# A change to a kernel

A Trainium2 kernel in raw Bass. Each change is traced through the code before it is run; then its result is given, and at the end why.

## The inputs

From the reference program:

~~~python
kernel_name = 'mk_recurrent_d1_jaxref_r2_ae2d22'
~~~

The reference program's inputs, by name, type and shape:

~~~text
L0_attn_x: float32 [4, 1024, 1024]
L0_attn_wq: float32 [1024, 1024]
L0_attn_wk: float32 [256, 1024]
L0_attn_wv: float32 [256, 1024]
L0_attn_wo: float32 [1024, 1024]
L0_ffn_in_gamma: float32 [1024]
L0_ffn_in_beta: float32 [1024]
L0_ffn_agg_w: float32 [1024, 1024]
L0_ffn_agg_b: float32 [1024]
L0_ffn_pn_gamma: float32 [1024]
L0_ffn_pn_beta: float32 [1024]
L0_ffn_d1_w: float32 [1024, 4096]
L0_ffn_d1_b: float32 [4096]
L0_ffn_d2_w: float32 [4096, 1024]
L0_ffn_d2_b: float32 [1024]
L0_ffn_bc_w: float32 [1024, 1024]
L0_ffn_bc_b: float32 [1024]
L0_ffn_gate_w: float32 [1024, 1024]
L0_ffn_gate_b: float32 [1024]
L0_ffn_out_gamma: float32 [1024]
L0_ffn_out_beta: float32 [1024]
~~~

## The kernel

This version passes the check below. Parts that the changes do not touch are left out, as marked.

~~~python
from contextlib import ExitStack
import numpy as np
import concourse.bass as bass
from concourse import mybir
F32 = mybir.dt.float32
F32R = mybir.dt.float32r
BF16 = mybir.dt.bfloat16
ALU = mybir.AluOpType
ACT = mybir.ActivationFunctionType
AX = mybir.AxisListType
P = 128
B, T, D = 4, 1024, 1024
H, KV, HD = 32, 8, 32
REP = H // KV
FF = 4096
STEPS = 4
KT = D // P
NT = T // P
HALF = T // 2
EO = HD // 2
PAIRS = H // 8
GROUPS = B * KV
CH = FF // D
SCALE = HD ** -0.5
NEG = -1.0e30
EPS_X, EPS_F = 1e-5, 1e-6
def f32(ap):
    return ap.bitcast(F32)
# ... lines 29 to 35 left out
PROB_W = [1280, 3328]
ST = score_units(0) + score_units(1)
NST = len(ST)
HALF_ST = len(score_units(0))
LAST_UNIT = {(half, j): u for u, (half, j, _) in enumerate(ST)}
# ... lines 41 to 46 left out
MX = max_units()
NMX = len(MX)
MX_HALF = sum(1 for i, _, _ in MX if i < 4)
PLAN_TEXT = """
# ... lines 51 to 88 left out
PLAN = group_plan()
PV_ORDER = [e[1:] for slot in PLAN for e in slot if e[0] == "pv"]
NPV = len(PV_ORDER)
CARRIED = [(1, 6), (1, 7)]
ACT_PLAN = [[e for e in PLAN[u] if e[0] == "mt"] + [e for e in (PLAN[u - 1] if u else []) if e[0] != "mt"]
            for u in range(NST)]
MX_LATE = 20
NADD = 7
TRN = 7
SQUARE = 32
SPREAD = HALF // SQUARE
A0 = 6
def build_kernel(nc, x, wqT, wkT, wvT, woT, in_g, in_b, agg_w, agg_b, pn_g, pn_b, d1_w, d1_b, d2_w, d2_b,
                 bc_b, gate_w, gate_b, out_g, out_b, rope_c, rope_s, pick, out):
    def dram(name, shape, dt):
        return nc.dram_tensor(name, shape, dt, kind="Internal").ap()
# ... lines 105 to 109 left out
    with ExitStack() as outer:
        def osb(name, shape, dt):
            return outer.enter_context(nc.sbuf_tensor(name, shape, dt))
# ... lines 113 to 133 left out
def project_phase(nc, x, wqT, wkT, wvT, in_g, in_b, rope_c, rope_s, xt_d, q_d, k_d, v_d,
                  ident, ident16, mask_q, mask_k, mhalf, xlt, shared, qs0, ks0):
    NB = 2 * B
    NP = PAIRS + 1
    QK = PAIRS * 256
    WN = QK + 256 + KV * HD
    with ExitStack() as ctx:
        def sb(name, shape, dt):
            return ctx.enter_context(nc.sbuf_tensor(name, shape, dt))
        def ps(name, shape, dt):
            return ctx.enter_context(nc.psum_tensor(name, shape, dt))
        def sem(name):
            return ctx.enter_context(nc.semaphore(name))
        w1 = sb("w1", [P, KT, WN], F32R)
        w2 = sb("w2", [P, KT, WN], F32R)
        xin = sb("xin", [P, 4, D], F32)
        xt = [[shared[:, p], sb(f"xt{p}1", [P, KT, HALF], F32R)[:]] for p in range(2)]
        cs = sb("cs", [P, 2, T], F32)
        rt = sb("rt", [P, 4, HALF], F32)
# ... lines 153 to 158 left out
        rstd = sb("rstd", [P, 4], F32)
        xl, gl, bl = (xin[0:B, r, :] for r in range(3))
        lst, lmv, lve, lrs = bst[0:B, 0, :, :], mv[0:B, 0, :], ve[0:B, 0:1], rstd[0:B, 0:1]
        tr = [ps(f"tr{i}", [P, HALF], F32) for i in range(2)]
        eo = [ps(f"eo{i}", [P, 2, HALF], F32) for i in range(2)]
        pv = [ps(f"pv{i}", [P, 512], F32) for i in range(2)]
        const_ready = sem("p_const")
        w_in, w1_done, w2_done = [sem(f"p_w_in{i}") for i in range(4)], sem("p_w1"), sem("p_w2")
        cs_in = sem("p_cs_in")
        x_in, stats_done, rstd_done, xn_done = sem("p_x_in"), sem("p_stats"), sem("p_rstd"), sem("p_xn")
        stat_link, issue = sem("p_link"), sem("p_issue")
        tr_done, x1_done, x2_done = sem("p_tr"), sem("p_x1"), sem("p_x2")
        xt_out = [sem(f"p_xt_out{i}") for i in range(2)]
        pair_done, mul_done, rope_done = sem("p_pair"), sem("p_mul"), sem("p_rope")
        r1_done, r2_done, r_out = sem("p_r1"), sem("p_r2"), sem("p_r_out")
        v_done, vo_done, v_out = sem("p_v"), sem("p_vo"), sem("p_v_out")
        first_in = sem("p_first_in")
# ... lines 176 to 183 left out
        NW = len(wst)
        parts = ((0, QK), (QK, WN))
        srcs = [(wqT, 0, 0, QK), (wkT, 1, 0, 256), (wvT, 1, 256, KV * HD)]
        def x_block(n):
            return x[bass.ds(n * HALF, HALF)].rearrange("(t p) d -> p t d", p=P)
        @block.sync
        def _(sp):
            sp.dma_start(xin[:], x_block(0)).then_inc(x_in, 16)
            for k in range(KT):
                if k >= NW:
                    sp.wait_ge(w2_done, k - NW + 1)
                for src, place, c0, w in srcs:
                    sp.dma_start(wst[k % NW][place][:, c0:c0 + w], src[k * P:(k + 1) * P, :]).then_inc(w_in[k % NW], 16)
            sp.wait_ge(w2_done, KT)
            sp.dma_start(cs[:, 0, :], rope_c).then_inc(cs_in, 16)
            sp.dma_start(cs[:, 1, :], rope_s).then_inc(cs_in, 16)
            sp.wait_ge(tr_done, KT)
            sp.dma_start(xin[:], x_block(1)).then_inc(x_in, 16)
            def first_group():
                for p0, np_, part in ((0, 2 * HD, slice(0, 2)), (2 * HD, HD, slice(0, 1))):
                    sp.dma_start(f32(ks0[p0:p0 + np_]), k_d[0, part].rearrange("r e (f g) t -> (r e f) g t", g=KV)
                                 [:, 0, :]).then_inc(first_in, 16)
                for h in range(2):
                    for p0, part in ((0, 0), (HD, 0), (2 * HD, 1)):
                        sp.dma_start(f32(qs0[p0:p0 + HD, h]), q_d[0, part].rearrange("e (f g) t -> (e f) g t", g=2 * REP)
                                     [:, 0:REP, h * HALF:(h + 1) * HALF]).then_inc(first_in, 16)
            def turn(b, final):
                for half in range(2):
                    n = 2 * b + half
                    sp.wait_ge(x2_done, KT * n + KT)
                    for p in range(2):
                        sp.dma_start(xt_d[bass.ds(b, 1), p, :, :, half * HALF:(half + 1) * HALF]
                                     .rearrange("a p k t -> (a p) k t"), f32(xt[p][half])).then_inc(xt_out[half], 16)
                    if final and half:
                        sp.wait_ge(tr_done, KT * NB)
                        sp.dma_start(xl, x.rearrange("(b t) d -> b t d", b=B)[:, T - 1, :]).then_inc(xl_in, 16)
                        for dst, v in ((gl, in_g), (bl, in_b)):
                            sp.dma_start(dst, v.partition_broadcast(B)).then_inc(gb_in, 16)
                        sp.wait_ge(xt_out[0], 32 * B + 1)
                        sp.wait_ge(v_done, 4 * (NB - 1))
                        sp.wait_ge(r_out, 32 * NP * (NB - 1) + 1)
                        first_group()
                    for q in range(NP):
                        sp.wait_ge(r2_done, NP * n + q + 2)
                        dst, blk = (q_d, b * PAIRS + q) if q < PAIRS else (k_d, b)
                        for part, r in enumerate((r1, r2)):
                            sp.dma_start(dst[bass.ds(blk, 1), part, :, :, half * HALF:(half + 1) * HALF]
                                         .rearrange("a e p t -> (a p) e t"), f32(r[:])).then_inc(r_out, 16)
                    if not final:
                        sp.wait_ge(tr_done, KT * n + 2 * KT)
                        sp.dma_start(xin[:], x_block(n + 2)).then_inc(x_in, 16)
                    sp.wait_ge(vo_done, 4 * n + 4 + 2)
                    sp.dma_start(v_d[bass.ds(b * KV, KV), :, half * 4:half * 4 + 4, :].rearrange("g p t d -> p g (t d)"),
                                 vo[:].rearrange("p g t d -> p g (t d)")).then_inc(v_out, 16)
            with sp.Fori(0, B - 1) as b:
                turn(b, False)
            turn(B - 1, True)
            sp.wait_ge(x_in, 16 * NB)
            for i in range(2):
                sp.wait_ge(xt_out[i], 32 * B + 1)
            sp.wait_ge(v_out, 16 * NB + 1)
            sp.wait_ge(r_out, 32 * NP * NB + 1)
            sp.wait_ge(first_in, 16 * 8)
        @block.gpsimd
        def _(pool):
            nc.gpsimd.memset(mhalf[:], -0.5).then_inc(const_ready, 1)
            nc.gpsimd.memset(ident[:], 0.0).then_inc(const_ready, 1)
            nc.gpsimd.memset(mask_q[:], 0.0).then_inc(const_ready, 1)
            nc.gpsimd.memset(mask_k[:], 0.0).then_inc(const_ready, 1)
            pool.wait_ge(const_ready, 4)
            nc.gpsimd.affine_select(out=ident[:], in_=ident[:], compare_op=ALU.not_equal, fill=1.0, base=0,
                                    pattern=[[-1, P]], channel_multiplier=1).then_inc(const_ready, 1)
            nc.gpsimd.affine_select(out=mask_q[:, T - P:T], in_=mask_q[:, T - P:T], compare_op=ALU.is_ge, fill=NEG, base=0,
                                    pattern=[[-1, P]], channel_multiplier=1).then_inc(const_ready, 1)
            nc.gpsimd.affine_select(out=mask_k[:], in_=mask_k[:], compare_op=ALU.is_ge, fill=NEG, base=0,
                                    pattern=[[1, P]], channel_multiplier=-1).then_inc(const_ready, 1)
            pool.wait_ge(const_ready, 7)
            nc.gpsimd.tensor_copy(ident16[:], ident[:]).then_inc(const_ready, 1)
            def rstd_of(n):
                pool.wait_ge(stats_done, n + 1)
                nc.gpsimd.tensor_tensor(rstd[:], ve[:], mhalf[:], ALU.pow).then_inc(rstd_done, 1)
            rstd_of(0)
            def turn(b, final):
                for half in range(2):
                    n = 2 * b + half
                    if not (final and half):
                        rstd_of(n + 1)
                    for q in range(NP):
                        pool.wait_ge(r1_done, NP * n + q + 1)
                        nc.gpsimd.tensor_tensor(r2[:], rt[:, 0:2, :], f32(r1[:]), ALU.subtract).then_inc(r2_done, 1)
                        if final and half and q == 1:
                            for k in range(2):
                                pool.wait_ge(l_ve, k + 1)
                                nc.gpsimd.tensor_tensor(lrs, lve, mhalf[0:B, 0:1], ALU.pow).then_inc(l_rs, 1)
            with pool.Fori(0, B - 1) as b:
                turn(b, False)
            turn(B - 1, True)
        @block.scalar
        def _(act):
            def round_x(m, par, k):
                act.wait_ge(tr_done, KT * m + k + 1)
                nc.scalar.activation(xt[0][par][:, k, :], tr[k % 2][:], ACT.Copy).then_inc(x1_done, 1)
            for k in range(KT):
                act.wait_ge(w_in[k % NW], 48 * (k // NW + 1))
                for place, (c0, c1) in enumerate(parts):
                    last = nc.scalar.activation(w1[:, k, c0:c1], wst[k % NW][place], ACT.Copy)
                last.then_inc(w1_done, 1)
                round_x(0, 0, k)
            def turn(b, final):
                for half in range(2):
                    n = 2 * b + half
                    for q in range(NP):
                        for k in x_tiles(q, final and half):
                            if k == 0 and half == 0:
                                act.wait_ge(xt_out[1], 32 * b + 1)
                            elif k == 0:
                                act.wait_ge(xt_out[0], 32 * b + 33)
                            round_x(n + 1, 1 - half, k)
                        act.wait_ge(rope_done, NP * n + q + 1)
                        act.wait_ge(r_out, 32 * (NP * n + q) + 1)
                        nc.scalar.activation(r1[:], rt[:, 0:2, :], ACT.Copy).then_inc(r1_done, 1)
                    for t in range(4):
                        act.wait_ge(v_done, 4 * n + t + 1)
                        if t == 0:
                            act.wait_ge(v_out, 16 * n + 1)
                        nc.scalar.activation(vo[:, :, t, :], pv[t % 2][:, 0:KV * HD]
                                             .rearrange("p (g d) -> p g d", g=KV), ACT.Copy).then_inc(vo_done, 1)
                        for k in x_tiles(NP + t, final and half):
                            round_x(n + 1, 1 - half, k)
            with act.Fori(0, B - 1) as b:
                turn(b, False)
            turn(B - 1, True)
        @block.vector
        def _(dve):
            for w, v in ((r_out, 1), (xt_out[0], 1), (xt_out[1], 1), (v_out, 1), (r2_done, 1),
                         (mul_done, 2), (vo_done, 2)):
                dve.sem_inc(w, v)
            def statistics(m):
                dve.wait_ge(x_in, 16 * (m + 1))
                for t in range(4):
                    for c in range(2):
                        last = nc.vector.bn_stats(bst[:, t, c, :], xin[:, t, c * 512:(c + 1) * 512])
                last.then_inc(stat_link, 1)
                dve.wait_ge(stat_link, 2 * m + 1)
                dve.sem_inc(issue, 1)
                for t in range(4):
                    last = nc.vector.bn_aggr(mv[:, t, :], bst[:, t].rearrange("p a b -> p (a b)"))
                last.then_inc(stat_link, 1)
                dve.wait_ge(stat_link, 2 * m + 2)
                nc.vector.tensor_scalar(ve[:], mv[:, :, 1], EPS_X, None, ALU.add).then_inc(stats_done, 1)
            def normalise(m):
                dve.wait_ge(rstd_done, m + 1)
                for t in range(4):
                    nc.vector.tensor_scalar(xin[:, t, :], xin[:, t, :], mv[:, t, 0:1], rstd[:, t:t + 1],
                                            ALU.subtract, ALU.mult).then_inc(xn_done, 1)
            def rest_x(m, par, k):
                dve.wait_ge(x1_done, KT * m + k + 1)
                nc.vector.tensor_tensor(xt[1][par][:, k, :], tr[k % 2][:], f32(xt[0][par][:, k, :]),
                                        ALU.subtract).then_inc(x2_done, 1)
            def last_tokens():
                links = {"n": 0}
                def link(ins):
                    links["n"] += 1
                    ins.then_inc(l_link, 1)
                    dve.wait_ge(l_link, links["n"])
                dve.wait_ge(xl_in, 16)
                for k, eps in enumerate((EPS_X, EPS_F)):
                    for c in range(2):
                        last = nc.vector.bn_stats(lst[:, c, :], xl[:, c * 512:(c + 1) * 512])
                    link(last)
                    link(nc.vector.bn_aggr(lmv, lst.rearrange("p a b -> p (a b)")))
                    nc.vector.tensor_scalar(lve, lmv[:, 1:2], eps, None, ALU.add).then_inc(l_ve, 1)
                    dve.wait_ge(l_rs, k + 1)
                    link(nc.vector.tensor_scalar(xl, xl, lmv[:, 0:1], lrs, ALU.subtract, ALU.mult))
                dve.wait_ge(gb_in, 32)
                link(nc.vector.tensor_tensor(xl, xl, gl, ALU.mult))
                nc.vector.tensor_tensor(xl, xl, bl, ALU.add).then_inc(xl_done, 1)
            statistics(0)
            normalise(0)
            for k in range(KT):
                dve.wait_ge(w1_done, k + 1)
                for place, (c0, c1) in enumerate(parts):
                    last = nc.vector.tensor_tensor(w2[:, k, c0:c1], wst[k % NW][place], f32(w1[:, k, c0:c1]), ALU.subtract)
                last.then_inc(w2_done, 1)
                rest_x(0, 0, k)
            dve.wait_ge(cs_in, 32)
            def turn(b, final):
                for half in range(2):
                    n = 2 * b + half
                    tok = slice(half * HALF, (half + 1) * HALF)
                    for q in range(NP):
                        if q == 1 and not (final and half):
                            normalise(n + 1)
                        for k in x_tiles(q, final and half):
                            rest_x(n + 1, 1 - half, k)
                        bank = eo[(half + q) % 2]
                        dve.wait_ge(pair_done, NP * n + q + 1)
                        dve.wait_ge(r2_done, NP * n + q + 1)
                        for o, e, s in ((0, 0, 0), (1, 0, 1), (2, 1, 1), (3, 1, 0)):
                            last = nc.vector.tensor_tensor(rt[:, o, :], bank[:, e, :], cs[:, s, tok], ALU.mult)
                        last.then_inc(mul_done, 1)
                        dve.wait_ge(mul_done, NP * n + q + 3)
                        nc.vector.tensor_tensor(rt[:, 0, :], rt[:, 0, :], rt[:, 2, :], ALU.subtract)
                        nc.vector.tensor_tensor(rt[:, 1, :], rt[:, 1, :], rt[:, 3, :], ALU.add).then_inc(rope_done, 1)
                        if q == 0 and not (final and half):
                            statistics(n + 1)
                        if q == 1 and final and half:
                            last_tokens()
                        if q == 3 and final and half:
                            dve.wait_ge(xlt_full, 1)
                            nc.vector.tensor_copy(xlt[:], tr[0][:, 0:KT * B].rearrange("p (k r) -> p k r", r=B)).then_inc(xlt_done, 1)
                    for t in range(4):
                        for k in x_tiles(NP + t, final and half):
                            rest_x(n + 1, 1 - half, k)
            with dve.Fori(0, B - 1) as b:
                turn(b, False)
            turn(B - 1, True)
        @block.tensor
        def _(pe):
            def transpose_x(m, k, first=False):
                if k == 0:
                    pe.wait_ge(xn_done, 4 * m + 4)
                if not (first and k < 2):
                    pe.wait_ge(x2_done, KT * m + k - 1)
                for t in range(4):
                    last = nc.tensor.transpose(tr[k % 2][:, t * P:(t + 1) * P], xin[:, t, k * P:(k + 1) * P], ident[:])
                last.then_inc(tr_done, 1)
            def product(out, lhs, rhs):
                parts = [(0, 0), (0, 1), (1, 0)]
                for k in range(KT):
                    for a, c in parts:
                        last = nc.tensor.matmul(out, lhs[a](k), rhs[c](k), start=(k == 0 and (a, c) == (0, 0)),
                                                stop=(k == KT - 1 and (a, c) == (1, 0)))
                return last
            ws = (w1, w2)
            pe.wait_ge(const_ready, 8)
            for k in range(KT):
                transpose_x(0, k, first=True)
            pe.wait_ge(w2_done, KT)
            def turn(b, final):
                for half in range(2):
                    n = 2 * b + half
                    xs = [lambda k, p=p: xt[p][half][:, k, :] for p in range(2)]
                    pe.wait_ge(x2_done, KT * n + KT)
                    for q in range(NP):
                        bank = eo[(half + q) % 2]
                        pe.wait_ge(mul_done, NP * n + q + 1)
                        for e in range(2):
                            c0 = q * 256 + e * P
                            last = product(bank[:, e, :], [lambda k, w=w: w[:, k, c0:c0 + P] for w in ws], xs)
                            if e == 1:
                                last.then_inc(pair_done, 1)
                            for k in x_tiles(q, final and half)[e:e + 1]:
                                transpose_x(n + 1, k)
                        if q == 3 and final and half:
                            pe.wait_ge(xl_done, 1)
                            for k in range(KT):
                                last = nc.tensor.transpose(tr[0][:, k * B:(k + 1) * B], xl[:, k * P:(k + 1) * P], ident[0:B, 0:B])
                            last.then_inc(xlt_full, 1)
                    for t in range(4):
                        pe.wait_ge(vo_done, 4 * n + t + 1)
                        last = product(pv[t % 2][:, 0:KV * HD],
                                       [lambda k, p=p: xt[p][half][:, k, t * P:(t + 1) * P] for p in range(2)],
                                       [lambda k, w=w: w[:, k, QK + 256:WN] for w in ws])
                        last.then_inc(v_done, 1)
                        for k in x_tiles(NP + t, final and half):
                            transpose_x(n + 1, k)
            with pe.Fori(0, B - 1) as b:
                turn(b, False)
            turn(B - 1, True)
X_TR = [[], [], [0, 1], [2, 3], [4, 5], [6], [7], [], []]
def x_tiles(step, last_block):
    return [] if last_block else X_TR[step]
def attention_phase(nc, agg_w, agg_b, pn_g, pn_b, d1_w, d1_b, d2_w, d2_b, bc_b, pick,
                    q_d, k_d, v_d, y_d, ident, ident16, mask_q, mask_k, mhalf, bcast, xlt,
                    gate_w, xt_d, wch, xa, qs0, ks):
    QR = 3 * HD
    with ExitStack() as ctx:
        def sb(name, shape, dt):
            return ctx.enter_context(nc.sbuf_tensor(name, shape, dt))
        def ps(name, shape, dt):
            return ctx.enter_context(nc.psum_tensor(name, shape, dt))
        def sem(name):
            return ctx.enter_context(nc.semaphore(name))
# ... lines 468 to 524 left out
        TR_STEP = NT * TRN + 2
        def trb(s, c, par):
            return TR0 + s * TR_STEP + (2 * c + par) * TRN
        uses = [{"fa": 0, ("mt", 1): 1, "fb": 2, "ft": 3, ("ss", 1): 4, ("ss", 0): 5, ("mt", 0): 6},
                {"fa": 0, ("mt", 1): 1, "fb": 2, "ft": 3, ("ss", 1): 4, "l0": 5, ("ss", 0): 6, "l1": 7, ("mt", 0): 8},
                {"fa": 0, ("mt", 1): 1, "fb": 2, "ft": 3, ("ss", 1): 4, ("ss", 0): 5, "ga": 6, "gb": 7}]
        def turns(engine, turn):
            for s in range(STEPS):
                with engine.Fori(0, CH - 1) as c:
                    for par in range(2):
                        turn(s, c, par, uses[0])
                for par in range(2):
                    if s < STEPS - 1:
# ... lines 538 to 542 left out
        LAST = trb(STEPS - 1, CH - 1, 1) + len(uses[2])
        @block.sync
        def _(sp):
# ... lines 546 to 590 left out
            load_q(0, 1, 0)
            def turn(s, c, par, use, left=3):
                it = s * CH + c
                n = it * 2 + par
                nxt = 1 - par
                tb = trb(s, c, par)
                if left > 1:
                    sp.wait_ge(st_done, NST * n + 1)
                    load_k(nxt, n + 1)
                    load_q(1, nxt, it + par)
                    sp.wait_ge(pv_done, products((1, 7), n))
                    load_v(nxt, n + 1)
                sp.wait_ge(tr_free, tb + use[("mt", 1)] + 2)
                move_mt(1, par)
                cn = (c + par) % CH
                cw = (cn + CH * ((it + 1) // (STEPS * CH))) % (CH + 1)
                sp.wait_ge(tr_full, tb + use["fa"] + 1)
                load_w(0, d2_chunk(c) if par == 0 else d1_chunk(cw))
                if left > 2:
                    sp.wait_ge(st_done, NST * n + HALF_ST + 1)
                    load_q(0, par, it + 1)
                sp.wait_ge(tr_full, tb + use["fb"] + 1)
                load_w(1, d2_chunk(c) if par == 0 else d1_chunk(cw))
                if par == 1 and left > 1:
                    sp.wait_ge(hp_done, it + 1)
                    sp.dma_start(b1c[:], d1_b[bass.ds(cn, 1)].rearrange("a p k -> (a p) k")).then_inc(b1_in, 16)
                if left == 1:
                    sp.wait_ge(tr_full, tb + use[("ss", 0)] + 1)
                    sp.dma_start(picks, pick).then_inc(c_in, 16)
                    sp.wait_ge(tr_full, tb + use["ga"] + 1)
                    load_w(0, whole(gate_w))
                sp.wait_ge(yn_done, 2 * n + 3)
                store_y(1, n)
                if left == 1:
                    sp.wait_ge(tr_full, tb + use["gb"] + 1)
                    load_w(1, whole(gate_w))
                if left > 1:
                    sp.wait_ge(tr_free, tb + use[("mt", 0)] + 2)
                    move_mt(0, nxt)
                sp.wait_ge(yn_done, 2 * n + 4)
                store_y(0, n + 1)
# ... lines 632 to 644 left out
        def _(pool):
# ... lines 646 to 670 left out
            def normalise(half, n):
                pool.wait_ge(ys_done, 2 * n + 3 - half)
                pool.wait_ge(rc_done, 2 * n + 2 - half)
                nc.gpsimd.tensor_tensor(ys[half][:], ys[half][:], rinv[half][:], ALU.mult).then_inc(yn_done, 1)
            def late_additions(n):
                for k, j in enumerate((5, 6, 7)):
# ... lines 677 to 679 left out
                    nc.gpsimd.tensor_tensor(acc[:, :, c0:HALF], acc[:, :, c0:HALF], pr[1][:, :, at:at + HALF - c0],
                                            ALU.add).then_inc(add_done, 1)
            def turn(s, c, par, use, left=3):
                n = (s * CH + c) * 2 + par
                tb = trb(s, c, par)
                late_additions(n)
                pool.wait_ge(tr_full, tb)
                for j in (1, 2, 3):
                    at, c0 = prob_piece(0, j)
                    if j > 1:
                        pool.wait_ge(add0_done, 3 * n + j - 1)
                    pool.wait_ge(act_done, NST * n + LAST_UNIT[(0, j)] + 1 + A0)
                    other = pr[0][:, :, P:HALF] if j == 1 else acc0[:, :, c0 - P:HALF - P]
                    nc.gpsimd.tensor_tensor(acc0[:, :, c0 - P:HALF - P], other, pr[0][:, :, at:at + HALF - c0],
                                            ALU.add).then_inc(add0_done, 1)
                for j in (1, 2, 3, 4):
                    at = prob_piece(1, j)[0]
                    if j == 1:
                        pool.wait_ge(tr_full, tb + use[("ss", 1)] + 1)
                    else:
                        pool.wait_ge(add_done, NADD * n + 3 + j)
                    pool.wait_ge(act_done, NST * n + LAST_UNIT[(1, j)] + 1 + A0)
                    other = pr[1][:, :, 0:HALF] if j == 1 else acc[:]
                    nc.gpsimd.tensor_tensor(acc[:], other, pr[1][:, :, at:at + HALF], ALU.add).then_inc(add_done, 1)
                    if j == 1:
                        normalise(1, n)
                    if j == 2:
                        normalise(0, n)
                        if "l1" in use:
                            ln_pool(s + 1, tb + use["l1"])
# ... lines 710 to 717 left out
        def _(act):
            def copy_burst(tu):
                act.wait_ge(tr_full, tu + 1)
                nc.scalar.activation(fsb[:], trp[:], ACT.Copy).then_inc(tr_free, 1)
            def max_rows(half, tu):
                act.wait_ge(tr_full, tu + 1)
                nc.scalar.activation(mt[half][:], trp[0:REP * 4, 0:P], ACT.Copy).then_inc(tr_free, 1)
            def copy_y(half, k, pieces):
                act.wait_ge(pv_done, pieces)
                act.wait_ge(y_out[half], 16 * k + 1)
                nc.scalar.activation(ys[half][:], yp[:], ACT.Copy).then_inc(ys_done, 1)
            def squares(tu):
                act.wait_ge(tr_free, tu + 2)
                nc.scalar.activation(sq[:], cen[:], ACT.Square).then_inc(sq_done, 1)
            max_rows(0, 1)
            copy_burst(2)
            squares(5)
            def turn(s, c, par, use, left=3):
                it = s * CH + c
                n = it * 2 + par
                tb = trb(s, c, par)
                for u, (half, j, i) in enumerate(ST):
                    act.wait_ge(st_done, NST * n + u + 2)
                    if u == 0:
                        act.wait_ge(tr_full, tb)
                    if u == HALF_ST:
                        act.wait_ge(pv_done, NPV * n + 1)
                        act.wait_ge(add_done, NADD * n + 1)
                    if u == LAST_UNIT[(1, 4)] + 1:
                        act.wait_ge(tr_full, tb + use[("ss", 1)] + 1)
                    at, c0 = prob_piece(half, j)
                    at += i * P - half * HALF - c0
                    nc.scalar.activation(pr[half][:, :, at:at + P], stp[u % 2][:].rearrange("p (h t) -> p h t", h=REP),
                                         ACT.Exp, scale=SCALE).then_inc(act_done, 1)
                    for e in ACT_PLAN[u]:
                        if e[0] == "fc":
                            copy_burst(tb + use["fa"])
                        elif e[0] == "cy":
                            copy_y(e[1], n, products((1, 7) if e[1] else (0, 3), n))
                        elif e[0] == "gc":
                            if "ga" in use:
                                copy_burst(tb + use["ga"])
                        elif e[0] == "mt":
                            if e not in use:
                                continue
                            if e[1] == 0:
                                act.wait_ge(m_in[par], (it + 1) * 16)
                            elif par == 1:
                                act.wait_ge(m_in[2], (it + 1) * 16)
                            else:
                                act.wait_ge(st_done, n * NST + 1)
                            max_rows(e[1], tb + use[e])
                        elif e[0] == "lc" and "l0" in use:
                            squares(tb + use["l0"])
                        elif e[0] == "ge" and par == 0:
                            act.wait_ge(hp_done, it + 1)
                            nc.scalar.activation(h_in[:, :, 0:B], hpre[:], ACT.Gelu).then_inc(h_done, 1)
            turns(act, turn)
            copy_y(1, GROUPS, products((1, 7), GROUPS))
        @block.vector
        def _(dve):
            links = {"n": 0}
            def link(ins, base):
                links["n"] += 1
                ins.then_inc(link_s, 1)
                dve.wait_ge(link_s, base + links["n"])
# ... lines 784 to 850 left out
            BASE = links["n"]
            def turn(s, c, par, use, left=3):
                it = s * CH + c
                base = it * LINKS_TURN + s * LINKS_STEP + BASE
                if par == 0:
                    links["n"] = 0
                n = it * 2 + par
                tb = trb(s, c, par)
                for slot in PLAN:
                    for e in slot:
                        if e[0] == "mx":
                            ahead = e[1] < MX_LATE
                            if ahead and left == 1:
                                continue
                            row_max(e[1], (n + ahead) * NMX + e[1], 1 - par if ahead else par)
                        elif e[0] == "rc":
                            reciprocals(e[1], n, tb + use[("ss", e[1])])
                        elif e[0] == "fs":
                            add_burst(tb + use["fb"])
                        elif e[0] == "ft":
                            tu = tb + use["ft"]
                            if par == 0:
                                dve.wait_ge(b1_in, (it + 1) * 16)
                                chunk_out(tu, hpre[:], base, bc(b1c[:], B)).then_inc(tr_free, 1)
                                dve.wait_ge(tr_free, tu + 2)
                                dve.sem_inc(hp_done, 1)
                            else:
                                chunk_out(tu, th, base, th).then_inc(tr_free, 1)
                                dve.wait_ge(tr_free, tu + 2)
                                if left == 1:
                                    dve.sem_inc(t_done, 1)
                        elif e[0] == "pk" and left == 1:
                            dve.wait_ge(pick_done, e[1] + 1)
                            nc.vector.tensor_copy(bcast[:, e[1], :], mxp[e[1] % 2][:]).then_inc(bcast_done, 1)
                        elif e[0] == "gs" and "gb" in use:
                            add_burst(tb + use["gb"])
                            dve.wait_ge(tr_free, tb + use["gb"] + 2)
                            nc.vector.tensor_tensor(fsb[:], fsb[:], fbias[:], ALU.add).then_inc(t_done, 1)
                        elif e[0] == "ls" and "l0" in use:
                            layernorm_sum()
                        elif e[0] == "lc" and "l0" in use:
                            layernorm_centre(tb + use["l0"])
                        elif e[0] == "lq" and "l1" in use:
                            layernorm_squares(s + 1)
                        elif e[0] == "lv" and "l1" in use:
                            layernorm_var(tb + use["l1"])
                if par == 1:
                    assert links["n"] == LINKS_TURN + ("l0" in use) * LINKS_STEP, links["n"]
# ... lines 899 to 901 left out
        def _(pe):
            def scores_max(k, count, par, first=False):
                i, h0, per = MX[k]
                if not first:
# ... lines 906 to 976 left out
            def mean(tu, v, count):
                fill(tu)
                pe.wait_ge(ln_sum, count)
                nc.tensor.matmul(trp[:, 0:B], onesd[:], v[:], start=True, stop=True).then_inc(tr_full, 1)
            pe.wait_ge(k_in[0], 32)
            pe.wait_ge(q0_in[0], 48)
# ... lines 983 to 1003 left out
            last.then_inc(init_p, 1)
            def turn(s, c, par, use, left=3):
                it = s * CH + c
                n = it * 2 + par
# ... lines 1008 to 1086 left out
LINKS_TURN = 2
LINKS_STEP = 0
def output_phase(nc, x, woT, gate_b, out_g, out_b, xt_d, y_d, mhalf, bcast, wch, xa, ya, o2_last, out):
    TILES = B * NT
    with ExitStack() as ctx:
        def sb(name, shape, dt):
            return ctx.enter_context(nc.sbuf_tensor(name, shape, dt))
        def ps(name, shape, dt):
            return ctx.enter_context(nc.psum_tensor(name, shape, dt))
        def sem(name):
            return ctx.enter_context(nc.semaphore(name))
# ... lines 1098 to 1114 left out
        w1_done, w2_done, vec_in = sem("o_w1"), sem("o_w2"), sem("o_vec_in")
# ... lines 1116 to 1123 left out
        YA_AT = KT + 1
        @block.sync
        def _(sp):
            def load_x(n):
                return x[bass.ds(n * P, P), :]
            for k in range(KT):
                sp.wait_ge(w2_done, k + 1)
                sp.dma_start(wst[k], woT[k * P:(k + 1) * P, :]).then_inc(w_in[k], 16)
            sp.dma_start(xs[0], x[0:P, :]).then_inc(xs_in, 16)
            for r, v in enumerate((gate_b, out_g, out_b)):
                sp.wait_ge(w2_done, KT + r + 1)
                sp.dma_start(vecs[r], v.partition_broadcast(P)).then_inc(vec_in, 16)
            with sp.Fori(0, TILES // 2) as m:
                for par in range(2):
                    n = m * 2 + par
                    nn = (n + 1) % TILES
                    sp.wait_ge(out_done[1 - par], m * 16 + 1 if par == 0 else m * 16 + 17)
                    sp.dma_start(xs[1 - par], load_x(nn)).then_inc(xs_in, 16)
                    sp.wait_ge(a_done, n + 1)
                    sp.dma_start(out[bass.ds(n * P, P), :], a[par]).then_inc(out_done[par], 16)
            for par in range(2):
                sp.wait_ge(out_done[par], 16 * (TILES // 2) + 1)
            sp.wait_ge(xs_in, 16 * (TILES + 1))
        @block.gpsimd
        def _(pool):
            def load_xa(nn):
                pool.sem_inc(issue, 1)
                for part in range(2):
                    nc.gpsimd.dma_start(xa[part], xt_d[bass.ds(nn // NT, 1), part, :, :, bass.ds((nn % NT) * P, P)]
                                        .rearrange("a p k t -> (a p) k t")).then_inc(xa_in, 16)
            def load_ya(nn):
                pool.sem_inc(issue, 1)
                nc.gpsimd.dma_start(yr, y_d[bass.ds(1 + (nn // NT) * KV, KV), :, bass.ds((nn % NT) * P, P)]
                                    .rearrange("g p t -> p g t")).then_inc(ya_in, 16)
            def power(n, k):
                pool.wait_ge(ve_done, n * 2 + k + 1)
                nc.gpsimd.tensor_tensor(rstd[:, k:k + 1], ve[:], mhalf[:, 0:1], ALU.pow).then_inc(rstd_done, 1)
            load_ya(0)
            with pool.Fori(0, TILES) as n:
                pool.wait_ge(y2_done, n + 1)
                load_ya((n + 1) % TILES)
                pool.wait_ge(g_done, n + 1)
                load_xa((n + 1) % TILES)
                power(n, 0)
                power(n, 1)
            pool.wait_ge(xa_in, 32 * TILES)
            pool.wait_ge(ya_in, 16 * (TILES + 1))
        @block.scalar
        def _(act):
            for n, (w1, _, k) in enumerate(pieces):
                if n >= KT:
                    act.wait_ge(w_in[k], 16)
                nc.scalar.activation(w1[k], wst[k], ACT.Copy).then_inc(w1_done, 1)
                if n == YA_AT:
                    act.wait_ge(ya_in, 16)
                    nc.scalar.activation(ya[0], yr, ACT.Copy).then_inc(y1_done, 1)
            with act.Fori(0, TILES // 2) as m:
                for par in range(2):
                    n = m * 2 + par
                    act.wait_ge(gb_done, n + 1)
                    nc.scalar.activation(c[par], a[par], ACT.Sigmoid).then_inc(gate_done, 1)
                    act.wait_ge(z_done, n + 1)
                    nc.scalar.activation(c[par], a[par], ACT.Sigmoid).then_inc(sig_done, 1)
                    act.wait_ge(o_done, n + 1)
                    act.wait_ge(ya_in, 16 * (n + 2))
                    nc.scalar.activation(ya[0], yr, ACT.Copy).then_inc(y1_done, 1)
        @block.vector
        def _(dve):
            for w, v in ((out_done[0], 1), (out_done[1], 1), (o_free, 2)):
                dve.sem_inc(w, v)
            for n, (w1, w2, k) in enumerate(pieces):
                dve.wait_ge(w1_done, n + 1)
                nc.vector.tensor_tensor(w2[k], wst[k], f32(w1[k]), ALU.subtract).then_inc(w2_done, 1)
                if n == YA_AT:
                    dve.wait_ge(y1_done, 1)
                    nc.vector.tensor_tensor(ya[1], yr, f32(ya[0]), ALU.subtract).then_inc(y2_done, 1)
            dve.wait_ge(w2_done, 2 * KT)
            dve.wait_ge(vec_in, 48)
            LINKS = 10
            with dve.Fori(0, TILES // 2) as m:
                for par in range(2):
                    n = m * 2 + par
                    A, C, X = a[par], c[par], xs[par]
                    count = {"n": 0}
                    def link(ins):
                        count["n"] += 1
                        ins.then_inc(link_s, 1)
                        dve.wait_ge(link_s, n * LINKS + count["n"])
                    def stats(src, eps, which):
                        for cc in range(2):
                            last = nc.vector.bn_stats(bst[:, cc, :], src[:, cc * 512:(cc + 1) * 512])
                        link(last)
                        dve.sem_inc(issue_v, 1)
                        link(nc.vector.bn_aggr(mv[:], bst[:].rearrange("p a b -> p (a b)")))
                        nc.vector.tensor_scalar(ve[:], mv[:, 1:2], eps, None, ALU.add).then_inc(ve_done, 1)
                        dve.wait_ge(rstd_done, 2 * n + which + 1)
                    dve.wait_ge(g_done, n + 1)
                    dve.wait_ge(out_done[par], m * 16 + 1)
                    nc.vector.tensor_tensor(A, gp[par][:], vecs[0], ALU.add).then_inc(gb_done, 1)
                    dve.wait_ge(xs_in, 16 * (n + 1))
                    stats(X, EPS_X, 0)
                    dve.wait_ge(gate_done, n + 1)
                    link(nc.vector.tensor_scalar(A, X, mv[:, 0:1], rstd[:, 0:1], ALU.subtract, ALU.mult))
                    link(nc.vector.tensor_tensor(C, C, bcast[:, bass.ds(n // NT, 1), :]
                                                 .rearrange("p a d -> p (a d)"), ALU.mult))
                    link(nc.vector.tensor_tensor(A, A, C, ALU.add))
                    stats(A, EPS_F, 1)
                    link(nc.vector.tensor_scalar(A, A, mv[:, 0:1], rstd[:, 1:2], ALU.subtract, ALU.mult))
                    link(nc.vector.tensor_tensor(A, A, vecs[1], ALU.mult))
                    nc.vector.tensor_tensor(A, A, vecs[2], ALU.add).then_inc(z_done, 1)
                    dve.wait_ge(o_done, n + 1)
                    dve.wait_ge(z_done, n + 1)
                    dve.wait_ge(sig_done, n + 1)
                    link(nc.vector.tensor_tensor(A, A, C, ALU.mult))
                    nc.vector.tensor_tensor(A, op[par][:], A, ALU.mult).then_inc(o_free, 1)
                    dve.wait_ge(o_free, n + 3)
                    nc.vector.tensor_tensor(A, A, X, ALU.add).then_inc(a_done, 1)
                    dve.wait_ge(y1_done, n + 2)
                    nc.vector.tensor_tensor(ya[1], yr, f32(ya[0]), ALU.subtract).then_inc(y2_done, 1)
                    assert count["n"] == LINKS, count
        @block.tensor
        def _(pe):
            def product(bank, lhs, ws, first):
                for k in range(KT):
                    for pa, pw in ((0, 0), (1, 0), (0, 1)):
                        if first is not None and pa == 0 and pw == 0:
                            pe.wait_ge(w2_done, first + k + 1)
                        for half in range(2):
                            cols = slice(half * HALF, (half + 1) * HALF)
                            last = nc.tensor.matmul(bank[:, cols], lhs[pa][:, k, :], ws[pw][k][:, cols],
                                                    start=(k == 0 and (pa, pw) == (0, 0)),
                                                    stop=(k == KT - 1 and (pa, pw) == (0, 1)))
                return last
            def tile(n, par, first):
                if not first or n == 1:
                    pe.wait_ge(xa_in, 32 * n)
                if not first:
                    pe.wait_ge(gb_done, n - 1)
                product(gp[par], xa, (g1, g2), 0 if first else None).then_inc(g_done, 1)
                pe.wait_ge(y2_done, n + 1)
                pe.wait_ge(o_free, n + 1)
                product(op[par], ya, (o1, o2), KT if first else None).then_inc(o_done, 1)
            tile(0, 0, True)
            tile(1, 1, True)
            with pe.Fori(1, TILES // 2) as m:
                for par in range(2):
                    tile(m * 2 + par, par, False)
# ... lines 1271 to 1286 left out
def kernel(**inputs):
# ... lines 1288 to 1308 left out
    for name, v in arrays.items():
        named[f"in_{name}"] = np.ascontiguousarray(v)
        aps[name] = nc.dram_tensor(f"in_{name}", v.shape, mybir.dt.from_np(v.dtype), kind="ExternalInput").ap()
    aps["out"] = nc.dram_tensor("out", (B * T, D), F32, kind="ExternalOutput").ap()
# ... lines 1313 to 1316 left out
~~~

## The check

Each version is built for the chip and then run in the instruction-level simulator with its race detector on. The run must end, and the outputs must be finite and agree with the reference within bounds. A version can fail by a data race, a semaphore race, a deadlock, NaN or inf, wrong values, a read of memory that it has not written, or a refusal by the build. The simulator fills memory that was never written with NaN and refuses most reads of bytes that still belong to an earlier tile.

## Change 1, to the kernel above

~~~diff
--- before.py
+++ after.py
@@ -166,6 +166,7 @@
         w_in, w1_done, w2_done = [sem(f"p_w_in{i}") for i in range(4)], sem("p_w1"), sem("p_w2")
         cs_in = sem("p_cs_in")
         x_in, stats_done, rstd_done, xn_done = sem("p_x_in"), sem("p_stats"), sem("p_rstd"), sem("p_xn")
+        x_first = [sem(f"p_x_first{i}") for i in range(4)]
         stat_link, issue = sem("p_link"), sem("p_issue")
         tr_done, x1_done, x2_done = sem("p_tr"), sem("p_x1"), sem("p_x2")
         xt_out = [sem(f"p_xt_out{i}") for i in range(2)]
@@ -188,7 +189,8 @@
             return x[bass.ds(n * HALF, HALF)].rearrange("(t p) d -> p t d", p=P)
         @block.sync
         def _(sp):
-            sp.dma_start(xin[:], x_block(0)).then_inc(x_in, 16)
+            for tile in range(4):
+                sp.dma_start(xin[:, tile, :], x[tile * P:(tile + 1) * P, :]).then_inc(x_first[tile], 16)
             for k in range(KT):
                 if k >= NW:
                     sp.wait_ge(w2_done, k - NW + 1)
@@ -238,7 +240,7 @@
             with sp.Fori(0, B - 1) as b:
                 turn(b, False)
             turn(B - 1, True)
-            sp.wait_ge(x_in, 16 * NB)
+            sp.wait_ge(x_in, 16 * (NB - 1))
             for i in range(2):
                 sp.wait_ge(xt_out[i], 32 * B + 1)
             sp.wait_ge(v_out, 16 * NB + 1)
@@ -263,19 +265,20 @@
                 pool.wait_ge(stats_done, n + 1)
                 nc.gpsimd.tensor_tensor(rstd[:], ve[:], mhalf[:], ALU.pow).then_inc(rstd_done, 1)
             rstd_of(0)
-            def turn(b, final):
+            def turn(b, final, first=False):
                 for half in range(2):
                     n = 2 * b + half
-                    if not (final and half):
-                        rstd_of(n + 1)
                     for q in range(NP):
+                        if q == (1 if first and not half else 0) and not (final and half):
+                            rstd_of(n + 1)
                         pool.wait_ge(r1_done, NP * n + q + 1)
                         nc.gpsimd.tensor_tensor(r2[:], rt[:, 0:2, :], f32(r1[:]), ALU.subtract).then_inc(r2_done, 1)
                         if final and half and q == 1:
                             for k in range(2):
                                 pool.wait_ge(l_ve, k + 1)
                                 nc.gpsimd.tensor_tensor(lrs, lve, mhalf[0:B, 0:1], ALU.pow).then_inc(l_rs, 1)
-            with pool.Fori(0, B - 1) as b:
+            turn(0, False, True)
+            with pool.Fori(1, B - 1) as b:
                 turn(b, False)
             turn(B - 1, True)
         @block.scalar
@@ -289,11 +292,11 @@
                     last = nc.scalar.activation(w1[:, k, c0:c1], wst[k % NW][place], ACT.Copy)
                 last.then_inc(w1_done, 1)
                 round_x(0, 0, k)
-            def turn(b, final):
+            def turn(b, final, first=False):
                 for half in range(2):
                     n = 2 * b + half
                     for q in range(NP):
-                        for k in x_tiles(q, final and half):
+                        for k in x_tiles(q, final and half, first and not half):
                             if k == 0 and half == 0:
                                 act.wait_ge(xt_out[1], 32 * b + 1)
                             elif k == 0:
@@ -308,9 +311,10 @@
                             act.wait_ge(v_out, 16 * n + 1)
                         nc.scalar.activation(vo[:, :, t, :], pv[t % 2][:, 0:KV * HD]
                                              .rearrange("p (g d) -> p g d", g=KV), ACT.Copy).then_inc(vo_done, 1)
-                        for k in x_tiles(NP + t, final and half):
+                        for k in x_tiles(NP + t, final and half, first and not half):
                             round_x(n + 1, 1 - half, k)
-            with act.Fori(0, B - 1) as b:
+            turn(0, False, True)
+            with act.Fori(1, B - 1) as b:
                 turn(b, False)
             turn(B - 1, True)
         @block.vector
@@ -318,9 +322,12 @@
             for w, v in ((r_out, 1), (xt_out[0], 1), (xt_out[1], 1), (v_out, 1), (r2_done, 1),
                          (mul_done, 2), (vo_done, 2)):
                 dve.sem_inc(w, v)
-            def statistics(m):
-                dve.wait_ge(x_in, 16 * (m + 1))
+            def statistics(m, first=False):
+                if not first:
+                    dve.wait_ge(x_in, 16 * m)
                 for t in range(4):
+                    if first:
+                        dve.wait_ge(x_first[t], 16)
                     for c in range(2):
                         last = nc.vector.bn_stats(bst[:, t, c, :], xin[:, t, c * 512:(c + 1) * 512])
                 last.then_inc(stat_link, 1)
@@ -358,7 +365,7 @@
                 dve.wait_ge(gb_in, 32)
                 link(nc.vector.tensor_tensor(xl, xl, gl, ALU.mult))
                 nc.vector.tensor_tensor(xl, xl, bl, ALU.add).then_inc(xl_done, 1)
-            statistics(0)
+            statistics(0, True)
             normalise(0)
             for k in range(KT):
                 dve.wait_ge(w1_done, k + 1)
@@ -367,14 +374,14 @@
                 last.then_inc(w2_done, 1)
                 rest_x(0, 0, k)
             dve.wait_ge(cs_in, 32)
-            def turn(b, final):
+            def turn(b, final, first=False):
                 for half in range(2):
                     n = 2 * b + half
                     tok = slice(half * HALF, (half + 1) * HALF)
                     for q in range(NP):
-                        if q == 1 and not (final and half):
+                        if q == (2 if first and not half else 1) and not (final and half):
                             normalise(n + 1)
-                        for k in x_tiles(q, final and half):
+                        for k in x_tiles(q, final and half, first and not half):
                             rest_x(n + 1, 1 - half, k)
                         bank = eo[(half + q) % 2]
                         dve.wait_ge(pair_done, NP * n + q + 1)
@@ -385,7 +392,7 @@
                         dve.wait_ge(mul_done, NP * n + q + 3)
                         nc.vector.tensor_tensor(rt[:, 0, :], rt[:, 0, :], rt[:, 2, :], ALU.subtract)
                         nc.vector.tensor_tensor(rt[:, 1, :], rt[:, 1, :], rt[:, 3, :], ALU.add).then_inc(rope_done, 1)
-                        if q == 0 and not (final and half):
+                        if q == (1 if first and not half else 0) and not (final and half):
                             statistics(n + 1)
                         if q == 1 and final and half:
                             last_tokens()
@@ -393,9 +400,10 @@
                             dve.wait_ge(xlt_full, 1)
                             nc.vector.tensor_copy(xlt[:], tr[0][:, 0:KT * B].rearrange("p (k r) -> p k r", r=B)).then_inc(xlt_done, 1)
                     for t in range(4):
-                        for k in x_tiles(NP + t, final and half):
+                        for k in x_tiles(NP + t, final and half, first and not half):
                             rest_x(n + 1, 1 - half, k)
-            with dve.Fori(0, B - 1) as b:
+            turn(0, False, True)
+            with dve.Fori(1, B - 1) as b:
                 turn(b, False)
             turn(B - 1, True)
         @block.tensor
@@ -417,15 +425,32 @@
                 return last
             ws = (w1, w2)
             pe.wait_ge(const_ready, 8)
+            def early_pairs(k):
+                pe.wait_ge(w2_done, k + 1)
+                pe.wait_ge(x2_done, k + 1)
+                for q in range(EARLY):
+                    for e in range(2):
+                        c0 = q * 256 + e * P
+                        for a, c in ((0, 0), (0, 1), (1, 0)):
+                            last = nc.tensor.matmul(eo[q][:, e, :], ws[a][:, k, c0:c0 + P], xt[c][0][:, k, :],
+                                                    start=(k == 0 and (a, c) == (0, 0)),
+                                                    stop=(k == KT - 1 and (a, c) == (1, 0)))
+                    if k == KT - 1:
+                        last.then_inc(pair_done, 1)
+            pe.wait_ge(mul_done, EARLY)
             for k in range(KT):
                 transpose_x(0, k, first=True)
-            pe.wait_ge(w2_done, KT)
-            def turn(b, final):
+                if k >= 1:
+                    early_pairs(k - 1)
+            early_pairs(KT - 1)
+            def turn(b, final, first=False):
                 for half in range(2):
                     n = 2 * b + half
                     xs = [lambda k, p=p: xt[p][half][:, k, :] for p in range(2)]
                     pe.wait_ge(x2_done, KT * n + KT)
                     for q in range(NP):
+                        if first and not half and q < EARLY:
+                            continue
                         bank = eo[(half + q) % 2]
                         pe.wait_ge(mul_done, NP * n + q + 1)
                         for e in range(2):
@@ -433,7 +458,7 @@
                             last = product(bank[:, e, :], [lambda k, w=w: w[:, k, c0:c0 + P] for w in ws], xs)
                             if e == 1:
                                 last.then_inc(pair_done, 1)
-                            for k in x_tiles(q, final and half)[e:e + 1]:
+                            for k in x_tiles(q, final and half, first and not half)[e:e + 1]:
                                 transpose_x(n + 1, k)
                         if q == 3 and final and half:
                             pe.wait_ge(xl_done, 1)
@@ -446,14 +471,17 @@
                                        [lambda k, p=p: xt[p][half][:, k, t * P:(t + 1) * P] for p in range(2)],
                                        [lambda k, w=w: w[:, k, QK + 256:WN] for w in ws])
                         last.then_inc(v_done, 1)
-                        for k in x_tiles(NP + t, final and half):
+                        for k in x_tiles(NP + t, final and half, first and not half):
                             transpose_x(n + 1, k)
-            with pe.Fori(0, B - 1) as b:
+            turn(0, False, True)
+            with pe.Fori(1, B - 1) as b:
                 turn(b, False)
             turn(B - 1, True)
 X_TR = [[], [], [0, 1], [2, 3], [4, 5], [6], [7], [], []]
-def x_tiles(step, last_block):
-    return [] if last_block else X_TR[step]
+EARLY = 2
+X_TR_FIRST = [[], [], [], [], [0, 1], [2, 3], [4, 5], [6, 7], []]
+def x_tiles(step, last_block, first_block):
+    return [] if last_block else X_TR_FIRST[step] if first_block else X_TR[step]
 def attention_phase(nc, agg_w, agg_b, pn_g, pn_b, d1_w, d1_b, d2_w, d2_b, bc_b, pick,
                     q_d, k_d, v_d, y_d, ident, ident16, mask_q, mask_k, mhalf, bcast, xlt,
                     gate_w, xt_d, wch, xa, qs0, ks):
~~~

### Trace

1. The hunks, with `NP = 5`, `KT = 8`, `NB = 8`.
- New semaphores `x_first[0..3]`.
- SP: block 0 of `x` comes in as four DMAs into `xin[:, tile, :]`, one semaphore each.
- SP: the final `x_in` wait drops to `16 * (NB - 1)`.
- Pool: turn 0 is peeled; `rstd_of(1)` moves to `q == 1`; the loop is `Fori(1, B - 1)`.
- ACT: turn 0 is peeled; `round_x` of block 1 follows `X_TR_FIRST`.
- DVE: `statistics` waits on `x_first[t]` or `x_in >= 16 * m`; for n = 0 `statistics(1)` moves to q = 1 and `normalise(1)` to q = 2; `rest_x` follows `X_TR_FIRST`.
- PE: `early_pairs` fills `eo[0]` and `eo[1]` during the first transposes; `pe.wait_ge(w2_done, KT)` is removed; q = 0, 1 are skipped for n = 0.
- `EARLY = 2`, `X_TR_FIRST`, and a third argument of `x_tiles`.

2. Do the `x_in` counts still agree? Block 1 brings it to 16. Non-final turns load `x_block(n + 2)` for n = 0..5, blocks 2..7, so the total is 7 × 16 = 112 = `16 * (NB - 1)`. `statistics(m)` waits for 16m: 16 for m = 1, 112 for m = 7. Block 2 is issued after `tr_done >= 16`, which follows `normalise(1)` and so `statistics(1)`; a later load cannot fill an earlier wait. `x[tile*P:(tile+1)*P, :]` is row `t*128 + p`, the same layout as `"(t p) d -> p t d"`. Each `x_first[t]` takes one DMA and one wait of 16.

3. Is accumulation in `early_pairs` sound? `eo[i]` is `[P, 2, 512]` fp32, so each `eo[q][:, e, :]` is 2 KiB, and every PSUM tensor printed is a multiple of 2 KiB. Four groups are open at once in four banks, with transposes into the `tr` banks between them. The Trainium skill, "PSUM — Partial Sum Buffer", states that the first matmul of a group clears the written-bits only of the bank holding its output, so these groups leave one another alone. `start` is set at k = 0, (0, 0) for each (q, e). Operands match `product`: `lhs[a]` is `ws[a]`, `rhs[c]` is `xt[c][0]`. Banks match DVE's `eo[(half + q) % 2]` for half 0: `eo[0]`, then `eo[1]`.

4. Are the early operands written first? `w2_done >= k + 1` follows `w1_done >= k + 1` on DVE, and `x2_done >= k + 1` follows `x1_done >= k + 1`. That covers `w1`, `w2`, `xt[0][0]` and `xt[1][0]` at tile k. `early_pairs(7)` waits `w2_done >= 8`, which replaces the removed wait. `mul_done >= 2` is met by the initial `sem_inc`. `pair_done` rises twice at k = 7, giving 1 and 2; PE's q = 2 gives 3, the value DVE waits for. The q = 0 increment sits on the last matmul of `eo[0]`, and "TensorE: Matmul & The Clock Gate" in the Trainium skill states that matmuls finish in program order, so e = 0 is complete too. DVE then reads `eo[0]` while PE writes `eo[1]`, a different bank.

5. Can the prologue hang? PE runs T0, T1, E0, T2, E1 and so on. E0 needs `x2_done >= 1`, from `rest_x(0, 0, 0)`, which needs `round_x` and T0. T2 needs `x2_done >= 1` as well. Nothing on ACT or DVE in the prologue waits for an early matmul, so the chain advances.

6. Can n = 0 hang among DVE, Pool and ACT? DVE q = 0 needs `r2_done >= 1` (initial). Pool q = 0 needs `r1_done >= 1` and gives `r2_done = 2`. DVE q = 1 needs 2, runs, then `statistics(1)`. Pool q = 1 runs `rstd_of(1)` (waits `stats_done >= 2`), then gives `r2_done = 3`. DVE q = 2 runs `normalise(1)` (`rstd_done >= 2`), then needs 3. No cycle. `x_in >= 16` comes from SP before its `turn`, after `tr_done >= 8`. The writes to `bst`, `mv`, `ve` and `rstd` keep their order: statistics, power, normalise.

7. Transposes at steps 4 to 7. PE step 4 issues T0 and T1 under `[e:e + 1]`; `xn_done >= 8` was given at DVE q = 2. `pair_done = 5` is incremented before T1, T1 waits `x2_done >= 8`, and DVE step 4 runs `rest_x` 0 and 1 first. Then PE runs V0, T2 (9), T3 (10), V1, T4 (11), T5 (12), V2, T6, T7, V3. ACT runs vo0, round 2, 3, vo1, round 4, 5. V2 waits `vo_done >= 3`, given by vo0. `tr[k % 2]` is rewritten only after `x2_done >= KT*m + k - 1`, which is the read of tile k − 2. ACT's `xt_out[1] >= 1` at k = 0 is initial, and `xt[p][1]` has no earlier reader. This part closes.

8. SP is unchanged in `turn`, so its order at n = 0 must fit the new timing. It stores `r1`/`r2` for q = 0..4 (last wait `r2_done >= 6`), then waits `tr_done >= 16`, then `vo_done >= 6`. `tr_done = 16` needs T7, which needs V2 and `x2_done >= 14`. ACT's waits on SP are `r_out >= 32q + 1` (up to 129, from q = 3's stores), `xt_out[1] >= 1` and `v_out >= 1` (both initial). None lies behind the `tr_done` wait, so T7 is reached.

9. Does the later load of block 2 block n = 1? SP issues it after T7, stores `vo`, then at half 1 waits `x2_done >= 16`. DVE at n = 1, q = 0 ropes and then waits `x_in >= 32`, already issued. ACT n = 1, q = 0 waits `r_out >= 161`, issued at n = 0. ACT's `xt_out[0] >= 33` at q = 2 was issued at the start of n = 0. Pool's `rstd_of(2)` at q = 0 stands where it stood before the q loop.

10. Is `xin` safe when block 1 lands? SP waits `tr_done >= 8`, after all block 0 transposes, which follow `normalise(0)` and the four `x_first` waits. Block 2 overwrites `xin` after `tr_done >= 16`, the last read of block 1. Whether the staging `wst` aliases another buffer is set in lines that are left out; the early matmuls read only `w1`, `w2` and `xt[.][0]`.

11. PE q = 2 rewrites `eo[0]` after `mul_done >= 3`, the increment on DVE's last q = 0 multiply; q = 3 rewrites `eo[1]` after 4. With PE now ahead, each of these thresholds is still met only by DVE's increments in order. `Fori(1, 3)` runs b = 1, 2, a start form also used in `output_phase` as `pe.Fori(1, TILES // 2)`; with turns 0 and 3 outside, all four are covered. The `act`, `dve` and `pe` calls of `x_tiles` all pass three arguments. The semaphore total cannot be formed, since declarations are left out; four are added.

12. No step reached a failure. The riskiest new accesses are the early matmuls on `w2[:, k]` and `xt[1][0][:, k]`, closed by `pe.wait_ge(w2_done, k + 1)` and `pe.wait_ge(x2_done, k + 1)`, and the late transposes, closed by `pe.wait_ge(x2_done, KT * m + k - 1)`. What remains open is the semaphore budget and aliasing in the omitted lines. The version is expected to pass.

Verdict before the run: it passes the check (chance of passing: 85 in 100).

### Result

The version passed the check. It also gave the right result on a Trainium2 chip.

## Why change 1 passed

A near version deadlocked:

~~~text
DeadlockException: Deadlock detected!
simulate(): machine quiescent with 53 timeline(s) still parked — deadlock:
  core 0 I-17605: parked on SemWait { wait: SyncWait { sync_type: semaphore, id: 127, ant_name: Some("p_r2"), wait_mode: sem_ge_reg, wait_value: None, wait_reg: Some("SP_tmp_113") }, receive_overhead_ns: 0 }
  core 0 I-1771: parked on SemWait { wait: SyncWait { sync_type: semaphore, id: 124, ant_name: Some("p_mul"), wait_mode: sem_ge_imm, wait_value: Some(4), wait_reg: None }, receive_overhead_ns: 29 }
[cut]
~~~

From that version to this one:

~~~diff
--- before.py
+++ after.py
@@ -266,10 +266,10 @@
                 nc.gpsimd.tensor_tensor(rstd[:], ve[:], mhalf[:], ALU.pow).then_inc(rstd_done, 1)
             rstd_of(0)
-            def turn(b, final):
+            def turn(b, final, first=False):
                 for half in range(2):
                     n = 2 * b + half
-                    if not (final and half):
-                        rstd_of(n + 1)
                     for q in range(NP):
+                        if q == (1 if first and not half else 0) and not (final and half):
+                            rstd_of(n + 1)
                         pool.wait_ge(r1_done, NP * n + q + 1)
                         nc.gpsimd.tensor_tensor(r2[:], rt[:, 0:2, :], f32(r1[:]), ALU.subtract).then_inc(r2_done, 1)
@@ -278,5 +278,6 @@
                                 pool.wait_ge(l_ve, k + 1)
                                 nc.gpsimd.tensor_tensor(lrs, lve, mhalf[0:B, 0:1], ALU.pow).then_inc(l_rs, 1)
-            with pool.Fori(0, B - 1) as b:
+            turn(0, False, True)
+            with pool.Fori(1, B - 1) as b:
                 turn(b, False)
             turn(B - 1, True)
~~~

The weak place is Pool's order in the first half-block, n = 0. The change moves `statistics(n + 1)` on DVE to q = 1, after `dve.wait_ge(r2_done, NP * n + q + 1)`, which needs 2 there. Only Pool's q = 0 `tensor_tensor(r2[:], ...)` lifts `r2_done` from its initial 1 to 2.

In the near version Pool still called `rstd_of(n + 1)` before its q loop, so it waited for `stats_done >= 2` before that subtraction. Pool waited on DVE's statistics, and DVE waited on Pool's `r2_done`. In the original kernel the same Pool lines were safe, because `statistics(1)` ran at q = 0, which needs only `r2_done >= 1`.

The message fits. SP is parked on `p_r2`, likely `sp.wait_ge(r2_done, NP * n + q + 2)` at value 2. The wait on `p_mul` for 4 is likely PE's q = 3 wait: DVE's q = 0 raises `mul_done` from 2 to 3, and its q = 1 multiply never issues. Pool's own wait is not in the printed part.

The rule comes from the code: an engine passes its waits in program order, so a wait must not precede an increment that its producer needs. `if q == (1 if first and not half else 0) and not (final and half):` with `turn(0, False, True)` puts `rstd_of(1)` after Pool's q = 0.

The trace in hindsight. Step 6 decided it: it ordered Pool's q = 0, `r2_done = 2`, DVE's `statistics(1)` and then `rstd_of(1)`, the chain that the near version broke. Step 3's bank placement of `eo` follows from the printed 2 KiB multiples. Step 10 left the aliasing of `wst` to left-out lines, and step 11 left the semaphore total unformed. The build and the simulator run settle the semaphore budget and the `Fori(1, B - 1)` form; the correct result on the chip shows no harm from aliasing in that run.

To carry over. When a producer such as `statistics` moves to a later step of a peeled first turn, find the engine that waits for it and check that its wait does not stand before an increment (here `r2_done`) that the producer's engine needs first.
